# A change to a kernel

A Trainium2 kernel in Tile for eight cores. Each change is traced through the code before it is run; then its result is given, and at the end why.

## The inputs

From the reference program:

~~~python
kernel_name = 'mk_seq_postln_d2_jaxref_r4_0cb0ba'
~~~

The reference program's inputs, by name, type and shape, before any split over the cores:

~~~text
L0_attn_x: bfloat16 [8, 512, 256]
L0_attn_Wqkv: bfloat16 [256, 768]
L0_attn_bqkv: bfloat16 [768]
L0_attn_Wout: bfloat16 [256, 256]
L0_attn_bout: bfloat16 [256]
L0_ffn_base_W: bfloat16 [256, 256]
L0_ffn_base_b: bfloat16 [256]
L0_ffn_shared_A: bfloat16 [16, 256]
L0_ffn_shared_B: bfloat16 [256, 16]
L0_ffn_routed_A: bfloat16 [6, 16, 256]
L0_ffn_routed_B: bfloat16 [6, 256, 16]
L0_ffn_router_W: bfloat16 [6, 256]
L0_ffn_router_b: bfloat16 [6]
L1_attn_w_qkv: bfloat16 [256, 768]
L1_attn_w_proj: bfloat16 [256, 256]
L1_attn_b_proj: bfloat16 [256]
L1_ffn_router_w: bfloat16 [256, 8]
L1_ffn_router_b: bfloat16 [8]
L1_ffn_sw1: bfloat16 [256, 512]
L1_ffn_sb1: bfloat16 [512]
L1_ffn_sw2: bfloat16 [512, 256]
L1_ffn_sb2: bfloat16 [256]
L1_ffn_rw1: bfloat16 [8, 256, 512]
L1_ffn_rb1: bfloat16 [8, 512]
L1_ffn_rw2: bfloat16 [8, 512, 256]
L1_ffn_rb2: bfloat16 [8, 256]
~~~

## The kernel

This version passes the check below. Lines that stand in the diff are not repeated here, as marked.

~~~python
import contextlib
import numpy as np
import ml_dtypes
import concourse.bass as bass
from concourse import mybir
BF = mybir.dt.bfloat16
F32 = mybir.dt.float32
U32 = mybir.dt.uint32
ACT = mybir.ActivationFunctionType
ALU = mybir.AluOpType
AX = mybir.AxisListType
PSUM = bass.MemoryType.PSUM
bf16 = ml_dtypes.bfloat16
def input_shard_spec():
    return {"L0_attn_x": (("core_a", "core_b", "hbm"), None, None)}
def _split3(v):
    v = np.asarray(v, np.float64)
    a = v.astype(bf16).astype(np.float64)
    b = (v - a).astype(bf16).astype(np.float64)
    c = (v - a - b).astype(bf16).astype(np.float64)
    return a, b, c
def _consts():
    start = 2.0 ** (-(2.0 ** -1))
    slopes = np.asarray([start ** i for i in range(16)], np.float32).astype(np.float64)
    pos = np.arange(512)
    mv = np.stack([pos % 128, pos // 128 * 128, np.ones(512), np.ones(512)])
    st = np.zeros((4, 2, 4, 4, 32))
    for g in range(4):
        for h in range(4):
            a = _split3(4.0 * slopes[4 * g + h])
            for r in range(3):
                st[0, 0, g, h, 16 + r] = 1.0
                st[1, 0, g, h, 19 + r] = 1.0
                st[2, 0, g, h, 22 + r] = a[r]
                st[2, 0, g, h, 25 + r] = a[r]
                st[2, 1, g, h, 16 + r] = -a[r]
                st[2, 1, g, h, 19 + r] = -a[r]
                st[0, 1, g, h, 22 + r] = 1.0
                st[1, 1, g, h, 25 + r] = 1.0
    i = np.arange(128)
    ed = np.exp(-slopes[None, :, None] * np.abs(i[:, None, None] - i[None, None, :]))
# ... lines 42 to 51 stand in the diff
    return mv, st, ed, one, sgn
def kernel(tc, ins, outs):
    nc = tc.nc
    out = outs[0]
    V, S, G, T, D = nc.vector, nc.scalar, nc.gpsimd, nc.tensor, nc.sync
    mv_n, st_n, ed_n, one_n, sg_n = _consts()
    tmv = nc.inline_tensor(mv_n.astype(bf16), name="c_mv")
    tst = nc.inline_tensor(st_n.astype(bf16), name="c_st")
    ted = nc.inline_tensor(ed_n.astype(bf16), name="c_ed")
    ton = nc.inline_tensor(one_n.astype(bf16), name="c_on")
    misc = np.zeros((128, 16), np.float32)
    misc[:, 0:8] = np.arange(8)[None]
    misc[:, 8:9] = sg_n
# ... lines 65 to 71 stand in the diff
        ps = stk.enter_context(tc.tile_pool(name="ps", bufs=2, space=PSUM))
        xin = ins["L0_attn_x"].rearrange("b (t p) d -> p (b t) d", p=128)
        xs = cp.tile([128, 4, 256], BF, name="xs")
        D.dma_start(out=xs[:], in_=xin)
# ... lines 76 to 85 stand in the diff
        D.dma_start(out=cst[0:3, :, :, :, 0:16], in_=tst[0:3, :, :, :, 0:16])
        D.dma_start(out=cst[3:4, :, :, :, 0:16],
                    in_=ins["L0_attn_bqkv"][0:512].rearrange("(o a g h r) -> o a g h r", o=1, a=2, g=4, h=4))
        cmv = cp.tile([4, 512], BF, name="cmv")
        S.dma_start(out=cmv[:], in_=tmv[:, :])
        ms = cp.tile([128, 16], F32, name="ms")
        S.dma_start(out=ms[:], in_=tms[:, :])
        iota8, sgn, mhalf, epst = ms[:, 0:8], ms[:, 8:9], ms[:, 9:10], ms[:, 10:11]
        bv = cp.tile([128, 256], BF, name="bv")
        D.dma_start(out=bv[:], in_=ins["L0_attn_bqkv"][512:768].partition_broadcast(128))
# ... lines 96 to 107 stand in the diff
        G.memset(ra[:], 0.0)
        D.dma_start(out=ra[0:6, :], in_=ins["L0_ffn_router_W"][:, :])
        D.dma_start(out=ra[8:24, :], in_=ins["L0_ffn_shared_A"][:, :])
        D.dma_start(out=ra[24:120, :], in_=ins["L0_ffn_routed_A"].rearrange("e r d -> (e r) d"))
        rb = cp.tile([128, 2, 7, 16], BF, name="rb")
        D.dma_start(out=rb[:, :, 0, :], in_=ins["L0_ffn_shared_B"].rearrange("(k p) r -> p k r", p=128))
        for k in range(2):
            D.dma_start(out=rb[:, k, 1:7, :],
# ... lines 116 to 127 stand in the diff
        D.dma_start(out=wpj[:], in_=ins["L1_attn_w_proj"].rearrange("(k p) n -> p k n", p=128))
        bp = cp.tile([128, 256], BF, name="bp")
        D.dma_start(out=bp[:], in_=ins["L1_attn_b_proj"][:].partition_broadcast(128))
        rtw = cp.tile([128, 2, 8], BF, name="rtw")
        D.dma_start(out=rtw[:], in_=ins["L1_ffn_router_w"].rearrange("(k p) n -> p k n", p=128))
        r1 = cp.tile([36, 128], BF, name="r1")
        D.dma_start(out=r1[0:32, :], in_=ins["L1_ffn_rb1"].rearrange("e (h p) -> (e h) p", p=128))
        D.dma_start(out=r1[32:36, :], in_=ins["L1_ffn_sb1"].rearrange("(h p) -> h p", p=128))
        r2 = cp.tile([9, 256], BF, name="r2")
        D.dma_start(out=r2[0:8, :], in_=ins["L1_ffn_rb2"][:, :])
        D.dma_start(out=r2[8:9, :], in_=ins["L1_ffn_sb2"][None, :])
        ew1 = cp.tile([128, 9, 2, 512], BF, name="ew1")
        ew2 = cp.tile([128, 9, 4, 256], BF, name="ew2")
        for e in range(9):
            a = ins["L1_ffn_rw1"][e] if e < 8 else ins["L1_ffn_sw1"]
            b = ins["L1_ffn_rw2"][e] if e < 8 else ins["L1_ffn_sw2"]
            D.dma_start(out=ew1[:, e], in_=a.rearrange("(k p) n -> p k n", p=128))
            D.dma_start(out=ew2[:, e], in_=b.rearrange("(k p) n -> p k n", p=128))
        wqp = cp.tile([128, 2, 2, 4, 4, 32], BF, name="wqp")
        V.memset(wqp[:].rearrange("p a k g h r -> p (a k g h r)").bitcast(U32), 0)
# ... lines 148 to 154 stand in the diff
            t = mt(tag)[:].bitcast(BF)
            o = 0
            m = srcs[0].shape[1]
            for s_ in srcs:
                kk = s_.shape[0]
                T.transpose(t[0:m, o:o + kk], s_, ident[0:kk, 0:kk])
                o += kk
            i_ = t[0:m, 0:o]
            if len(dst.shape) == 3:
                i_ = i_.rearrange("p (a b) -> p a b", a=dst.shape[1])
            ecopy(eng, out=dst, in_=i_)
        xT = cp.tile([128, 2, 512], BF, name="xT")
        for k in range(2):
            tp(xT[:, k, :], [xs[:, t, 128 * k:128 * k + 128] for t in range(4)], (V, S)[k], ("o", "m")[k])
        for a in (1, 0):
            for k in range(2):
                ecopy((V, G)[a], out=wqp[:, a, k, :, :, 0:16],
                      in_=wqkv[:, k, 256 * a:256 * a + 256].rearrange("p (g h r) -> p g h r", g=4, h=4))
        qa = [cp.tile([128, 512], BF, name=f"qa{g}") for g in range(4)]
        km = [cp.tile([128, 512], BF, name=f"km{g}") for g in range(4)]
        kp = [cp.tile([128, 512], BF, name=f"kp{g}") for g in range(4)]
        def qkproj(g, first=False):
            for a, dst in ((1, km[g]), (0, qa[g])):
                p_ = mt("o" if first else "m")
                for k in range(2):
                    T.matmul(p_[:], lhsT=wqp[:, a, k, g].rearrange("p h r -> p (h r)"), rhs=xT[:, k, :],
                             start=(k == 0), stop=False)
                T.matmul(p_[:], lhsT=cst[:, a, g].rearrange("p h r -> p (h r)"), rhs=cmv[:], start=False, stop=True)
                ecopy(S if (first and a == 0) else V, out=dst[:], in_=p_[:])
                if a:
                    (V if first else G).tensor_scalar(out=kp[g][:], in0=dst[:], scalar1=sgn, scalar2=None, op0=ALU.mult)
        def vproj(J):
            p_ = mt("m")
            for k in range(2):
                T.matmul(p_[:, 0:256], lhsT=xT[:, k, 128 * J:128 * J + 128], rhs=wqkv[:, k, 512:768],
                         start=(k == 0), stop=(k == 1))
            V.tensor_tensor(out=vaug[:, J, :, 0:16], in0=p_[:, 0:256].rearrange("p (h r) -> p h r", r=16),
                            in1=bv[:].rearrange("p (h r) -> p h r", r=16), op=ALU.add)
        w0 = cp.tile([128, 2, 256], BF, name="w0")
        ra_t = cp.tile([128, 2, 120], BF, name="ra_t")
        rb_t = cp.tile([112, 256], BF, name="rb_t")
        b1t = cp.tile([128, 36], F32, name="b1t")
        def prep_late():
            for k in range(2):
                tp(w0[:, k, :], [bw[:, o, 128 * k:128 * k + 128] for o in range(2)], V)
# ... lines 200 to 265 stand in the diff
            ix = wp.tile([128, 8], U32, tag="ix", name="ix")
            xf = wp.tile([128, 2], F32, tag="xf", name="xf")
            mk = wp.tile([128, 8], F32, tag="mk", name="mk")
            e_ = wp.tile([128, 8], F32, tag="e_", name="e_")
            em = wp.tile([128, 8], F32, tag="em", name="em")
            s_ = wp.tile([128, 2], F32, tag="ssum", name="ssum")
            V.max(out=m8[:], in_=lg)
            V.tensor_scalar(out=nm[:], in0=m8[:, 0:1], scalar1=-1.0, scalar2=None, op0=ALU.mult)
            S.activation(out=e_[:], in_=lg, func=ACT.Exp, bias=nm[:], accum_out=s_[:, 0:1])
            V.max_index(out=ix[:], in_max=m8[:], in_values=lg)
            V.tensor_copy(out=xf[:], in_=ix[:, 0:2])
            V.tensor_scalar(out=mk[:], in0=iota8, scalar1=xf[:, 0:1], scalar2=None, op0=ALU.is_equal)
            V.scalar_tensor_tensor(out=mk[:], in0=iota8, scalar=xf[:, 1:2], in1=mk[:], op0=ALU.is_equal, op1=ALU.add)
# ... lines 279 to 306 stand in the diff
            G.memset(w7[:, 0:1], 1.0)
            V.scalar_tensor_tensor(out=rv[:], in0=s_[:, 0:1], scalar=1e-6, in1=s_[:, 1:2], op0=ALU.mult, op1=ALU.add)
            V.reciprocal(out=rv[:], in_=rv[:])
            V.tensor_scalar(out=w7[:, 1:7], in0=em[:, 0:6], scalar1=rv[:], scalar2=None, op0=ALU.mult)
# ... lines 311 to 393 stand in the diff
            G.tensor_copy(out=wtb[t][:, 0:8], in_=wts[t][:, 0:8])
# ... lines 395 to 413 stand in the diff
                y_ = mt("o")
                for i, t in enumerate(ts):
                    for b in range(4):
                        T.matmul(y_[:, 256 * i:256 * i + 256], lhsT=h_[:, b, 128 * i:128 * i + 128], rhs=ew2[:, e, b, :],
                                 start=(b == 0), stop=(b == 3 and e < 8))
                    if e == 8:
                        T.matmul(y_[:, 256 * i:256 * i + 256], lhsT=wT[t][:], rhs=r2[:], start=False, stop=True)
                for i, t in enumerate(ts):
                    yi = y_[:, 256 * i:256 * i + 256]
                    if e < 8:
                        V.scalar_tensor_tensor(out=acc[t][:], in0=yi, scalar=wts[t][:, e:e + 1],
                                               in1=(x3 if e == 0 else acc)[t][:], op0=ALU.mult, op1=ALU.add)
                    else:
                        V.tensor_tensor(out=acc[t][:], in0=yi, in1=acc[t][:], op=ALU.add)
            first(0)
            for e in range(9):
                if e < 8:
                    first(e + 1)
                if e == 0 and hook:
                    hook()
                second(e)
                if e == 4:
# ... lines 436 to 482 stand in the diff
~~~

## The check

Each version is built for the chip and then run in the instruction-level simulator with its race detector on. The run must end, and the outputs must be finite and agree with the reference within bounds. A version can fail by a data race, a semaphore race, a deadlock, NaN or inf, wrong values, a read of memory that it has not written, or a refusal by the build. The simulator fills memory that was never written with NaN and refuses most reads of bytes that still belong to an earlier tile. Tile gives a tile its slot at its first write; tiles of one tag take their slots in the order in which the code first writes them, while other ready work may be reordered; a deadlock over slots is found when the kernel is built.

## Change 1, to the kernel above

~~~diff
--- before.py
+++ after.py
@@ -42,10 +42,7 @@
     ident = np.eye(128)
     bd = np.kron(np.eye(8), np.ones((16, 16)))
     bdc = np.kron(np.eye(8), np.ones((16, 1)))
-    dsel = np.zeros((128, 4, 32))
-    for g in range(4):
-        dsel[:, g, g::4] = 1.0
-    one = np.concatenate([ident, bd, bdc, dsel.reshape(128, 128)], 1)
+    one = np.concatenate([ident, bd, bdc], 1)
     sgn = np.ones((128, 1))
     for h in range(4):
         sgn[32 * h + 16:32 * h + 32] = -1.0
@@ -65,7 +62,6 @@
     misc[:, 9] = -0.5
     misc[:, 10] = 1e-5
     tms = nc.inline_tensor(misc, name="c_ms")
-    padr = nc.inline_tensor(np.full((1, 2), -1e30).astype(bf16), name="c_pad")
     with contextlib.ExitStack() as stk:
         cp = stk.enter_context(tc.tile_pool(name="cp", bufs=1))
         wp = stk.enter_context(tc.tile_pool(name="wp", bufs=3))
@@ -76,10 +72,9 @@
         wqkv = cp.tile([128, 2, 768], BF, name="wqkv")
         wv_ = ins["L0_attn_Wqkv"].rearrange("(k p) n -> p k n", p=128)
         S.dma_start(out=wqkv[:, :, 0:512], in_=wv_[:, :, 0:512])
-        on = cp.tile([128, 392], BF, name="on")
+        on = cp.tile([128, 264], BF, name="on")
         D.dma_start(out=on[:], in_=ton[:, :])
         ident, bdm, bdc = on[:, 0:128], on[:, 128:256], on[:, 256:264]
-        dsel = on[:, 264:392].rearrange("p (g c) -> p g c", g=4)
         S.dma_start(out=wqkv[:, :, 512:768], in_=wv_[:, :, 512:768])
         cst = cp.tile([4, 2, 4, 4, 32], BF, name="cst")
         D.dma_start(out=cst[:, :, :, :, 16:32], in_=tst[:, :, :, :, 16:32])
@@ -96,12 +91,10 @@
         ed = cp.tile([128, 16, 128], BF, name="ed")
         for g in range(4):
             D.dma_start(out=ed[:, 4 * g:4 * g + 4, :], in_=ted[:, 4 * g:4 * g + 4, :])
-        wo = cp.tile([128, 4, 256], BF, name="wo")
-        G.memset(wo[:], 0.0)
-        wov = ins["L0_attn_Wout"].rearrange("(g h r) d -> h r g d", g=4, h=4)
-        for h in range(4):
-            D.dma_start(out=wo[32 * h:32 * h + 16, :, :], in_=wov[h])
-        D.dma_start(out=wo[16:17, 0, :], in_=ins["L0_attn_bout"][None, :])
+        wo = cp.tile([128, 2, 256], BF, name="wo")
+        D.dma_start(out=wo[:], in_=ins["L0_attn_Wout"].rearrange("(k p) n -> p k n", p=128))
+        bo = cp.tile([128, 256], BF, name="bo")
+        D.dma_start(out=bo[:], in_=ins["L0_attn_bout"][:].partition_broadcast(128))
         bw = cp.tile([128, 2, 256], BF, name="bw")
         D.dma_start(out=bw[:], in_=ins["L0_ffn_base_W"].rearrange("(k p) n -> p k n", p=128))
         ra = cp.tile([128, 256], BF, name="ra")
@@ -116,12 +109,10 @@
                         in_=ins["L0_ffn_routed_B"][:, 128 * k:128 * k + 128, :].rearrange("e p r -> p e r"))
         bb = cp.tile([128, 256], BF, name="bb")
         D.dma_start(out=bb[:], in_=ins["L0_ffn_base_b"][:].partition_broadcast(128))
-        rbi = cp.tile([1, 16], BF, name="rbi")
-        D.dma_start(out=rbi[:, 0:6], in_=ins["L0_ffn_router_b"][None, :])
-        D.dma_start(out=rbi[:, 6:8], in_=padr[:, :])
-        D.dma_start(out=rbi[:, 8:16], in_=ins["L1_ffn_router_b"][None, :])
-        onr = cp.tile([1, 128], BF, name="onr")
-        G.memset(onr[:], 1.0)
+        rbi = cp.tile([128, 16], BF, name="rbi")
+        G.memset(rbi[:], -1e30)
+        D.dma_start(out=rbi[:, 0:6], in_=ins["L0_ffn_router_b"][:].partition_broadcast(128))
+        D.dma_start(out=rbi[:, 8:16], in_=ins["L1_ffn_router_b"][:].partition_broadcast(128))
         w1 = cp.tile([128, 2, 768], BF, name="w1")
         D.dma_start(out=w1[:], in_=ins["L1_attn_w_qkv"].rearrange("(k p) n -> p k n", p=128))
         wpj = cp.tile([128, 2, 256], BF, name="wpj")
@@ -148,7 +139,7 @@
         vaug = cp.tile([128, 4, 16, 32], BF, name="vaug")
         G.memset(vaug[:], 1.0)
         def mt(tag="m"):
-            return ps.tile([128, 512], F32, tag=tag, name="mt_" + tag, bufs={"m": 1, "o": 2, "d": 1}.get(tag, 2))
+            return ps.tile([128, 512], F32, tag=tag, name="mt_" + tag, bufs=2)
         def ecopy(eng, **kw):
             (eng.copy if eng is S else eng.tensor_copy)(**kw)
         def tp(dst, srcs, eng, tag="m"):
@@ -200,66 +191,75 @@
                 tp(ra_t[:, k, :], [ra[0:120, 128 * k:128 * k + 128]], V)
             tp(rb_t[:], [rb[:, k].rearrange("p e r -> p (e r)") for k in range(2)], V)
             tp(b1t[:], [r1[0:36, :]], V)
-        att = cp.tile([128, 4, 512], BF, name="att")
-        units = [(qq, g, pp) for qq in range(4) for g in range(4) for pp in range(2)]
+        attok = [cp.tile([128, 16, 16], BF, name=f"attok{t}") for t in range(4)]
+        dens = cp.tile([128, 4, 16], F32, name="dens")
+        units = [(qq, g, jp) for q0 in (0, 2) for g in range(4) for qq in (q0, q0 + 1) for jp in range(2)]
         ptiles, otiles = {}, {}
         def emit_s(u):
-            qq, g, pp = u
-            s_ = ps.tile([128, 2, 4, 128], F32, tag="s", name="s", bufs=2)
+            qq, g, jp = u
+            s_ = ps.tile([128, 2, 2, 2, 128], F32, tag="s", name="s", bufs=2)
             qs = slice(128 * qq, 128 * qq + 128)
-            for J in range(4):
+            for jj in range(2):
+                J = 2 * jp + jj
                 ks = slice(128 * J, 128 * J + 128)
-                for hh in range(2):
-                    r = 32 * (2 * pp + hh)
-                    n = 16 if J == qq else 32
-                    kk = km if J <= qq else kp
-                    T.matmul(s_[:, hh, J, :], lhsT=kk[g][r:r + n, ks], rhs=qa[g][r:r + n, qs], start=True, stop=True)
-            p_ = wp.tile([128, 2, 4, 128], BF, tag="p", name="p", bufs=4)
+                n = 16 if J == qq else 32
+                kk = km if J <= qq else kp
+                for h in (0, 2, 1, 3):
+                    T.matmul(s_[:, h // 2, jj, h % 2, :], lhsT=kk[g][32 * h:32 * h + n, ks],
+                             rhs=qa[g][32 * h:32 * h + n, qs], start=True, stop=True)
+            p_ = wp.tile([128, 2, 2, 2, 128], BF, tag="p", name="p", bufs=5)
             S.activation(out=p_[:], in_=s_[:], func=ACT.Exp, scale=0.25)
-            h0 = 4 * g + 2 * pp
-            eng = G if u != units[-1] else V
-            eng.tensor_tensor(out=p_[:, :, qq, :], in0=p_[:, :, qq, :], in1=ed[:, h0:h0 + 2, :], op=ALU.mult)
+            if qq // 2 == jp:
+                eng = G if u not in units[-4:] else V
+                pd = p_[:, :, qq % 2, :, :]
+                eng.tensor_tensor(out=pd, in0=pd,
+                                  in1=ed[:, 4 * g:4 * g + 4, :].rearrange("p (a b) q -> p a b q", a=2), op=ALU.mult)
             ptiles[u] = p_
         def emit_pv(u):
-            qq, g, pp = u
+            qq, g, jp = u
             if qq not in otiles:
-                otiles[qq] = (mt("o"), mt("d"))
-            o_, d_ = otiles[qq]
+                otiles[qq] = mt("o")
+            o_ = otiles[qq]
             p_ = ptiles.pop(u)
-            Js = [J for J in range(4) if J != qq] + [qq]
-            for n, J in enumerate(Js):
-                for hh in range(2):
-                    h = 2 * pp + hh
+            for jj in ((1, 0) if (qq // 2 == jp and qq % 2 == 0) else (0, 1)):
+                J = 2 * jp + jj
+                for h in range(4):
+                    if jp == 0:
+                        st = jj == (1 if (qq == 0) else 0)
+                        sp = False
+                    else:
+                        st = False
+                        sp = jj == (0 if (qq == 2) else 1)
                     T.matmul(o_[32 * h:32 * h + 32, 128 * g:128 * g + 128], lhsT=vaug[:, J, 4 * g + h, :],
-                             rhs=p_[:, hh, J, :], start=(n == 0), stop=(n == 3), tile_position=(0, 32 * h))
-            for n, J in enumerate(Js):
-                for hh in range(2):
-                    h = 2 * pp + hh
-                    T.matmul(d_[32 * h:32 * h + 32, 0:128], lhsT=dsel[:, g, :],
-                             rhs=p_[:, hh, J, :], start=(g == 0 and n == 0), stop=(g == 3 and n == 3),
-                             tile_position=(0, 32 * h))
-        def norm(qq):
-            o_, d_ = otiles.pop(qq)
-            rc = wp.tile([128, 128], F32, tag="rc", name="rc")
-            rbc = wp.tile([128, 4, 128], F32, tag="rbc", name="rbc")
-            V.reciprocal(out=rc[:], in_=d_[:, 0:128])
-            for g in range(4):
-                V.stream_shuffle(out=rbc[:, g, :], in_=rc[:], mask=[g] * 32)
-            V.tensor_tensor(out=att[:, :, 128 * qq:128 * qq + 128], in0=o_[:].rearrange("p (g q) -> p g q", g=4),
-                            in1=rbc[:], op=ALU.mult)
-        def layernorm(r_, dst, fast):
+                             rhs=p_[:, h // 2, jj, h % 2, :], start=st, stop=sp, tile_position=(0, 32 * h))
+        def norm(qq, gp, fast):
+            o_ = otiles[qq]
+            oe = wp.tile([128, 256], BF, tag="oe", name="oe")
+            ecopy(S if fast else V, out=oe[:], in_=o_[:, 256 * gp:256 * gp + 256])
+            t_ = mt("m")[:].bitcast(BF)
+            for i in range(2):
+                T.transpose(t_[:, 128 * i:128 * i + 128], oe[:, 128 * i:128 * i + 128], ident)
+            tv = t_[:, 0:256].rearrange("p (h c) -> p h c", c=32)
+            rc = wp.tile([128, 8], F32, tag="rcn", name="rcn")
+            V.reciprocal(out=rc[:], in_=tv[:, :, 16])
+            V.tensor_tensor(out=attok[qq][:, 8 * gp:8 * gp + 8, :], in0=tv[:, :, 0:16],
+                            in1=rc[:].unsqueeze(2).broadcast_to([128, 8, 16]), op=ALU.mult)
+            V.tensor_copy(out=dens[:, qq, 8 * gp:8 * gp + 8], in_=tv[:, :, 16])
+        def stats(r_, shift=None):
             bs = wp.tile([128, 6], F32, tag="bs", name="bs")
             mv = wp.tile([128, 2], F32, tag="mv", name="mv")
-            rs = wp.tile([128, 1], F32, tag="rs", name="rs")
+            rs = wp.tile([128, 1], F32, tag="rs", name="rs", bufs=5)
             V.bn_stats(out=bs[:], in_=r_)
             V.bn_aggr(out=mv[:], in_=bs[:])
-            if fast:
-                S.activation(out=rs[:], in_=mv[:, 1:2], func=ACT.Ln, bias=epst)
-                S.activation(out=rs[:], in_=rs[:], func=ACT.Exp, scale=-0.5)
-            else:
-                G.tensor_tensor(out=rs[:], in0=mv[:, 1:2], in1=epst, op=ALU.add)
-                G.tensor_tensor(out=rs[:], in0=rs[:], in1=mhalf, op=ALU.pow)
+            G.tensor_scalar(out=rs[:], in0=mv[:, 1:2], scalar1=1e-5, scalar2=-0.5, op0=ALU.add, op1=ALU.pow)
+            return mv, rs
+        def layernorm(r_, dst):
+            mv, rs = stats(r_)
             V.tensor_scalar(out=dst, in0=r_, scalar1=mv[:, 0:1], scalar2=rs[:], op0=ALU.subtract, op1=ALU.mult)
+        def center(r_, dst):
+            mv, rs = stats(r_)
+            V.tensor_scalar(out=dst, in0=r_, scalar1=mv[:, 0:1], scalar2=None, op0=ALU.subtract)
+            return rs
         def top2(lg):
             m8 = wp.tile([128, 8], F32, tag="m8", name="m8")
             nm = wp.tile([128, 1], F32, tag="nm", name="nm")
@@ -279,28 +279,34 @@
             V.scalar_tensor_tensor(out=em[:], in0=e_[:], scalar=1.0, in1=mk[:], op0=ALU.mult, op1=ALU.mult,
                                    accum_out=s_[:, 1:2])
             return em, s_
-        def bigs(name):
-            return [cp.tile([128, 256], BF, name=f"{name}_{t}") for t in range(4)], \
-                   [cp.tile([128, 2, 128], BF, name=f"{name}T_{t}") for t in range(4)]
-        x1, x1T = bigs("x1")
-        x2, x2T = bigs("x2")
+        x2 = [cp.tile([128, 256], BF, name=f"x2_{t}") for t in range(4)]
         x3 = [cp.tile([128, 256], BF, name=f"x3_{t}") for t in range(4)]
         x3T = [cp.tile([128, 2, 256], BF, name=f"x3T_{h}") for h in range(2)]
+        xsb = cp.tile([128, 4, 256], F32, name="xsb")
+        x2b = [cp.tile([128, 256], F32, name=f"x2b_{t}") for t in range(4)]
+        kq = [cp.tile([128, 512], BF, name=f"kq{t}") for t in range(4)]
+        qT = [cp.tile([128, 2, 128], BF, name=f"qT{t}") for t in range(4)]
+        va = [cp.tile([128, 2, 129], BF, name=f"va{t}") for t in range(4)]
         def l0_tail(t, fast):
-            ts = slice(128 * t, 128 * t + 128)
-            tags = ["o", "s2", "m", "o"] if fast else ["m"] * 4
+            ev = S if fast else V
+            aT = wp.tile([128, 2, 128], BF, tag="aT", name="aT")
+            tp(aT[:], [attok[t][:, 8 * k:8 * k + 8, :].rearrange("p h c -> p (h c)") for k in range(2)], ev, "m")
             p_ = mt("m")
-            for g in range(4):
-                T.matmul(p_[:, 0:256], lhsT=att[:, g, ts], rhs=wo[:, g, :], start=(g == 0), stop=(g == 3))
+            for k in range(2):
+                T.matmul(p_[:, 0:256], lhsT=aT[:, k, :], rhs=wo[:, k, :], start=(k == 0), stop=(k == 1))
             rr = wp.tile([128, 256], F32, tag="rr", name="rr")
-            V.tensor_tensor(out=rr[:], in0=p_[:, 0:256], in1=xs[:, t, :], op=ALU.add)
-            layernorm(rr[:], x1[t][:], fast)
-            tp(x1T[t][:], [x1[t][:, 128 * k:128 * k + 128] for k in range(2)], V, "o" if fast else "m")
-            pr = mt("m")
-            for k in range(2):
-                T.matmul(pr[:, 0:120], lhsT=x1T[t][:, k, :], rhs=ra_t[:, k, :], start=(k == 0), stop=False)
-            T.matmul(pr[:, 0:8], lhsT=onr[:], rhs=rbi[:, 0:8], start=False, stop=True)
-            em, s_ = top2(pr[:, 0:8])
+            V.tensor_tensor(out=rr[:], in0=p_[:, 0:256], in1=xsb[:, t, :], op=ALU.add)
+            xc = wp.tile([128, 256], BF, tag="xc", name="xc")
+            rs = center(rr[:], xc[:])
+            xcT = wp.tile([128, 2, 128], BF, tag="xcT", name="xcT")
+            tp(xcT[:], [xc[:, 128 * k:128 * k + 128] for k in range(2)], ev, "m")
+            pr = mt("o" if fast else "m")
+            for k in range(2):
+                T.matmul(pr[:, 0:120], lhsT=xcT[:, k, :], rhs=ra_t[:, k, :], start=(k == 0), stop=(k == 1))
+            p2 = mt("m")
+            lg = wp.tile([128, 8], F32, tag="lg", name="lg")
+            V.scalar_tensor_tensor(out=lg[:], in0=pr[:, 0:8], scalar=rs[:], in1=rbi[:, 0:8], op0=ALU.mult, op1=ALU.add)
+            em, s_ = top2(lg[:])
             hs = wp.tile([128, 112], BF, tag="hs", name="hs")
             rv = wp.tile([128, 1], F32, tag="rv", name="rv")
             w7 = wp.tile([128, 7], F32, tag="w7", name="w7")
@@ -311,83 +317,97 @@
             V.tensor_tensor(out=hs[:].rearrange("p (e r) -> p e r", r=16),
                             in0=pr[:, 8:120].rearrange("p (e r) -> p e r", r=16),
                             in1=w7[:].unsqueeze(2).broadcast_to([128, 7, 16]), op=ALU.mult)
+            hT = wp.tile([112, 128], BF, tag="hT", name="hT")
+            tp(hT[:], [hs[:]], ev, "o" if fast else "m")
+            for k in range(2):
+                T.matmul(p2[:, 0:256], lhsT=xcT[:, k, :], rhs=w0[:, k, :], start=(k == 0), stop=False)
+            for k in range(2):
+                T.matmul(p2[:, 128 * k:128 * k + 128], lhsT=xcT[:, k, :], rhs=ident, start=False, stop=False)
+            T.matmul(p2[:, 0:256], lhsT=hT[:], rhs=rb_t[:], start=False, stop=True)
             r2_ = wp.tile([128, 256], F32, tag="rr", name="rr2")
-            G.tensor_tensor(out=r2_[:], in0=x1[t][:], in1=bb[:], op=ALU.add)
-            hT = wp.tile([112, 128], BF, tag="hT", name="hT")
-            tp(hT[:], [hs[:]], V, "o" if fast else "m")
-            p2 = mt("m")
-            for k in range(2):
-                T.matmul(p2[:, 0:256], lhsT=x1T[t][:, k, :], rhs=w0[:, k, :], start=(k == 0), stop=False)
-            T.matmul(p2[:, 0:256], lhsT=hT[:], rhs=rb_t[:], start=False, stop=True)
-            V.tensor_tensor(out=r2_[:], in0=p2[:, 0:256], in1=r2_[:], op=ALU.add)
-            layernorm(r2_[:], x2[t][:], fast)
-            tp(x2T[t][:], [x2[t][:, 128 * k:128 * k + 128] for k in range(2)], V, "o" if fast else "m")
-        kq = [cp.tile([128, 512], BF, name=f"kq{t}") for t in range(4)]
-        va = [cp.tile([128, 2, 129], BF, name=f"va{t}") for t in range(4)]
+            V.scalar_tensor_tensor(out=r2_[:], in0=p2[:, 0:256], scalar=rs[:], in1=bb[:], op0=ALU.mult, op1=ALU.add)
+            yc = wp.tile([128, 256], BF, tag="xc", name="yc")
+            rs2 = center(r2_[:], yc[:])
+            ycT = wp.tile([128, 2, 128], BF, tag="xcT", name="ycT")
+            tp(ycT[:], [yc[:, 128 * k:128 * k + 128] for k in range(2)], ev, "m")
+            pk = mt("m")
+            for k in range(2):
+                T.matmul(pk[:, 256:512], lhsT=ycT[:, k, :], rhs=w1[:, k, 256:512], start=(k == 0), stop=(k == 1))
+            pv = mt("o" if fast else "m")
+            for k in range(2):
+                T.matmul(pv[:, 0:256], lhsT=ycT[:, k, :], rhs=w1[:, k, 512:768], start=(k == 0), stop=(k == 1))
+            for k in range(2):
+                T.matmul(pk[:, 0:256], lhsT=ycT[:, k, :], rhs=w1[:, k, 0:256], start=(k == 0), stop=(k == 1))
+            a_ = wp.tile([128, 512], F32, tag="ea", name="ea")
+            b_ = wp.tile([128, 512], F32, tag="eb", name="eb")
+            for c in ((slice(256, 512), slice(0, 256)) if fast else (slice(0, 512),)):
+                V.tensor_scalar(out=a_[:, c], in0=pk[:, c], scalar1=rs2[:], scalar2=0.0, op0=ALU.mult, op1=ALU.min)
+                S.activation(out=b_[:, c], in_=a_[:, c], func=ACT.Exp)
+                if fast:
+                    S.activation(out=a_[:, c], in_=pk[:, c], func=ACT.Relu, scale=rs2[:])
+                else:
+                    V.tensor_scalar(out=a_[:, c], in0=pk[:, c], scalar1=rs2[:], scalar2=0.0, op0=ALU.mult, op1=ALU.max)
+                V.tensor_tensor(out=kq[t][:, c], in0=a_[:, c], in1=b_[:, c], op=ALU.add)
+                if c.start:
+                    V.tensor_scalar(out=va[t][:, :, 0:128], in0=pv[:, 0:256].rearrange("p (f c) -> p f c", f=2),
+                                    scalar1=rs2[:], scalar2=None, op0=ALU.mult)
+            if not fast:
+                V.tensor_scalar(out=va[t][:, :, 0:128], in0=pv[:, 0:256].rearrange("p (f c) -> p f c", f=2),
+                                scalar1=rs2[:], scalar2=None, op0=ALU.mult)
+            tp(qT[t][:], [kq[t][:, 128 * k:128 * k + 128] for k in range(2)], ev, "m")
+            G.tensor_scalar(out=x2b[t][:], in0=yc[:], scalar1=rs2[:], scalar2=None, op0=ALU.mult)
+            G.tensor_tensor(out=x2b[t][:], in0=x2b[t][:], in1=bp[:], op=ALU.add)
         for t in range(4):
             G.memset(va[t][:], 1.0)
-        def l1_kvq(t, fast):
-            p_ = mt("m")
-            for k in range(2):
-                T.matmul(p_[:, 0:256], lhsT=x2T[t][:, k, :], rhs=w1[:, k, 256:512], start=(k == 0), stop=(k == 1))
+        kvm = cp.tile([128, 2, 136], BF, name="kvm")
+        kvp = {}
+        def l1_kv(ts_, first, last):
+            if first:
+                kvp[0] = ps.tile([128, 2, 512], F32, tag="s", name="kvp", bufs=2)
+            p_ = kvp[0]
             for f in range(2):
-                for k in range(2):
-                    T.matmul(p_[:, 256 + 128 * f:384 + 128 * f], lhsT=w1[:, k, 128 * f:128 * f + 128],
-                             rhs=x2T[t][:, k, :], start=(k == 0), stop=(k == 1))
-            a_ = wp.tile([128, 512], F32, tag="ea", name="ea")
-            b_ = wp.tile([128, 512], F32, tag="eb", name="eb")
-            S.activation(out=a_[:], in_=p_[:], func=ACT.Relu, scale=-1.0)
-            S.activation(out=b_[:], in_=a_[:], func=ACT.Exp, scale=-1.0)
-            V.scalar_tensor_tensor(out=kq[t][:], in0=p_[:], scalar=0.0, in1=b_[:], op0=ALU.max, op1=ALU.add)
-            pv = mt("o" if fast else "m")
-            for k in range(2):
-                T.matmul(pv[:, 0:256], lhsT=x2T[t][:, k, :], rhs=w1[:, k, 512:768], start=(k == 0), stop=(k == 1))
-            V.tensor_copy(out=va[t][:, :, 0:128], in_=pv[:, 0:256].rearrange("p (f c) -> p f c", f=2))
-        kvm = cp.tile([128, 2, 136], BF, name="kvm")
-        def l1_kv():
-            for f in range(2):
-                p_ = mt(("o", "m")[f])
-                for t in range(4):
-                    T.matmul(p_[:, 0:129], lhsT=kq[t][:, 128 * f:128 * f + 128], rhs=va[t][:, f, :],
-                             start=(t == 0), stop=(t == 3))
-                V.tensor_scalar(out=kvm[:, f, 128:136], in0=bdc, scalar1=p_[:, 128:129], scalar2=None, op0=ALU.mult)
-                V.tensor_tensor(out=kvm[:, f, 0:128], in0=p_[:, 0:128], in1=bdm, op=ALU.mult)
+                for t in ts_:
+                    T.matmul(p_[:, f, 0:129], lhsT=kq[t][:, 256 + 128 * f:384 + 128 * f], rhs=va[t][:, f, :],
+                             start=(first and t == ts_[0]), stop=(last and t == ts_[-1]))
+            if last:
+                for f in range(2):
+                    V.tensor_scalar(out=kvm[:, f, 128:136], in0=bdc, scalar1=p_[:, f, 128:129], scalar2=None,
+                                    op0=ALU.mult)
+                    V.tensor_tensor(out=kvm[:, f, 0:128], in0=p_[:, f, 0:128], in1=bdm, op=ALU.mult)
         wts = [cp.tile([128, 9], F32, name=f"wts{t}") for t in range(4)]
         wtb = [cp.tile([128, 9], BF, name=f"wtb{t}") for t in range(4)]
         wT = [cp.tile([9, 128], BF, name=f"wT{t}") for t in range(4)]
         for t in range(4):
             G.memset(wtb[t][:], 1.0)
-        def l1_tail(t, fast=True):
-            yp = ps.tile([128, 2, 4, 128], F32, tag="s", name="yp", bufs=2)
+        def l1_tail(t):
+            yp = mt("o")
             for f in range(2):
-                T.matmul(yp[:, 0].rearrange("p a b -> p (a b)")[:, 136 * f:136 * f + 136], lhsT=kq[t][:, 256 + 128 * f:384 + 128 * f],
-                         rhs=kvm[:, f, :], start=True, stop=True)
-            ypv = yp[:, 0].rearrange("p a b -> p (a b)")[:, 0:272].rearrange("p (f c) -> p f c", f=2)
+                T.matmul(yp[:, 136 * f:136 * f + 136], lhsT=qT[t][:, f, :], rhs=kvm[:, f, :], start=True, stop=True)
+            ypv = yp[:, 0:272].rearrange("p (f c) -> p f c", f=2)
             rc = wp.tile([128, 2, 8], F32, tag="rcy", name="rcy")
             V.reciprocal(out=rc[:], in_=ypv[:, :, 128:136])
             y_ = wp.tile([128, 256], BF, tag="y_", name="y_")
-            for f in range(2):
-                V.tensor_tensor(out=y_[:, 128 * f:128 * f + 128].rearrange("p (h e) -> p h e", e=16),
-                                in0=ypv[:, f, 0:128].rearrange("p (h e) -> p h e", e=16),
-                                in1=rc[:, f].unsqueeze(2).broadcast_to([128, 8, 16]), op=ALU.mult)
+            V.tensor_tensor(out=y_[:].rearrange("p (f h e) -> p f h e", f=2, e=16),
+                            in0=ypv[:, :, 0:128].rearrange("p f (h e) -> p f h e", e=16),
+                            in1=rc[:].unsqueeze(3).broadcast_to([128, 2, 8, 16]), op=ALU.mult)
             yT = wp.tile([128, 2, 128], BF, tag="yT", name="yT")
-            tp(yT[:], [y_[:, 128 * k:128 * k + 128] for k in range(2)], S, "o")
+            tp(yT[:], [y_[:, 128 * k:128 * k + 128] for k in range(2)], S, "m")
+            p_ = mt("o")
+            for k in range(2):
+                T.matmul(p_[:, 0:256], lhsT=yT[:, k, :], rhs=wpj[:, k, :], start=(k == 0), stop=(k == 1))
             rr = wp.tile([128, 256], F32, tag="rr", name="rr3")
-            G.tensor_tensor(out=rr[:], in0=x2[t][:], in1=bp[:], op=ALU.add)
-            p_ = mt("o")
-            for k in range(2):
-                T.matmul(p_[:, 0:256], lhsT=yT[:, k, :], rhs=wpj[:, k, :], start=(k == 0), stop=(k == 1))
-            V.tensor_tensor(out=rr[:], in0=p_[:, 0:256], in1=rr[:], op=ALU.add)
-            layernorm(rr[:], x3[t][:], fast)
+            V.tensor_tensor(out=rr[:], in0=p_[:, 0:256], in1=x2b[t][:], op=ALU.add)
+            layernorm(rr[:], x3[t][:])
             tp(x3T[t // 2][:, :, 128 * (t % 2):128 * (t % 2) + 128],
                [x3[t][:, 128 * k:128 * k + 128] for k in range(2)], S, "m")
         def router1(t):
             xt = x3T[t // 2][:, :, 128 * (t % 2):128 * (t % 2) + 128]
-            pr = mt("d")
-            for k in range(2):
-                T.matmul(pr[:, 0:8], lhsT=xt[:, k, :], rhs=rtw[:, k, :], start=(k == 0), stop=False)
-            T.matmul(pr[:, 0:8], lhsT=onr[:], rhs=rbi[:, 8:16], start=False, stop=True)
-            em, s_ = top2(pr[:, 0:8])
+            pr = mt("o")
+            for k in range(2):
+                T.matmul(pr[:, 0:8], lhsT=xt[:, k, :], rhs=rtw[:, k, :], start=(k == 0), stop=(k == 1))
+            lg = wp.tile([128, 8], F32, tag="lg", name="lg1")
+            V.tensor_tensor(out=lg[:], in0=pr[:, 0:8], in1=rbi[:, 8:16], op=ALU.add)
+            em, s_ = top2(lg[:])
             rv = wp.tile([128, 1], F32, tag="rv", name="rv1")
             V.reciprocal(out=rv[:], in_=s_[:, 0:1])
             V.tensor_scalar(out=wts[t][:, 0:8], in0=em[:], scalar1=rv[:], scalar2=None, op0=ALU.mult)
@@ -395,19 +415,20 @@
         acc = [cp.tile([128, 256], F32, name=f"acc{t}") for t in range(4)]
         every = [cp.tile([128, 8, 256], BF, name=f"every{t}") for t in range(4)]
         fin = [cp.tile([128, 256], BF, name=f"fin{t}") for t in range(4)]
-        def moe(qh, hook=None):
-            ts = (2 * qh, 2 * qh + 1)
+        def moe(ts, hook=None):
+            nt = len(ts)
+            N = 128 * nt
+            xq = x3T[ts[0] // 2][:, :, 128 * (ts[0] % 2):128 * (ts[0] % 2) + N]
             hb = {}
             def first(e):
-                s_ = ps.tile([128, 2, 4, 128], F32, tag="s", name="sh", bufs=2)
-                s4 = s_[:].rearrange("p a b c -> p (a b c)").rearrange("p (b n) -> p b n", b=4)
-                h_ = wp.tile([128, 4, 256], BF, tag="h", name="h")
+                s_ = ps.tile([128, 4, N], F32, tag="s", name="sh", bufs=2)
+                h_ = wp.tile([128, 4, N], BF, tag="h", name="h")
                 for b in range(4):
                     for k in range(2):
-                        T.matmul(s4[:, b, :], lhsT=ew1[:, e, k, 128 * b:128 * b + 128],
-                                 rhs=x3T[qh][:, k, :], start=(k == 0), stop=(k == 1))
+                        T.matmul(s_[:, b, :], lhsT=ew1[:, e, k, 128 * b:128 * b + 128],
+                                 rhs=xq[:, k, :], start=(k == 0), stop=(k == 1))
                 for b in range(4):
-                    S.activation(out=h_[:, b, :], in_=s4[:, b, :], func=ACT.Gelu, bias=b1t[:, 4 * e + b:4 * e + b + 1])
+                    S.activation(out=h_[:, b, :], in_=s_[:, b, :], func=ACT.Gelu, bias=b1t[:, 4 * e + b:4 * e + b + 1])
                 hb[e] = h_
             def second(e):
                 h_ = hb.pop(e)
@@ -436,47 +457,47 @@
                     for t in ts:
                         tp(wT[t][:], [wtb[t][:]], V, "m")
             for t in ts:
-                layernorm(acc[t][:], fin[t][:], False)
+                layernorm(acc[t][:], fin[t][:])
         qkproj(0, True)
+        G.tensor_tensor(out=xsb[:], in0=xs[:], in1=bo[:].unsqueeze(1).broadcast_to([128, 4, 256]), op=ALU.add)
         pend = []
+        def pv_next():
+            v = pend.pop(0)
+            emit_pv(v)
+            qq, g, jp = v
+            if jp == 1 and g % 2 == 1:
+                norm(qq, g // 2, qq == 3 and g == 3)
         for n, u in enumerate(units):
             emit_s(u)
-            if n < 4:
-                vproj(n)
-            if n in (0, 2, 4):
-                qkproj(n // 2 + 1)
+            if n < 2:
+                vproj(2 * n)
+                vproj(2 * n + 1)
+            if n in (1, 5, 9):
+                qkproj(n // 4 + 1)
             pend.append(u)
-            if len(pend) > 1 and n >= 4:
-                while len(pend) > 1:
-                    v = pend.pop(0)
-                    emit_pv(v)
-                    if v[1] == 3 and v[2] == 1:
-                        norm(v[0])
-            if n == 8:
+            if n >= 3:
+                while len(pend) > (2 if n < 28 else 1):
+                    pv_next()
+            if n == 11:
                 prep_late()
-            if n in (11, 19, 27):
-                l0_tail(n // 8 - 1, False)
-                l1_kvq(n // 8 - 1, False)
-        emit_pv(pend.pop(0))
-        norm(3)
+            if n in (18, 23, 30):
+                l0_tail({18: 0, 23: 1, 30: 2}[n], False)
+        while pend:
+            pv_next()
+        l1_kv((0, 1, 2), True, False)
         l0_tail(3, True)
-        l1_kvq(3, True)
-        l1_kv()
-        l1_tail(0)
-        l1_tail(1)
-        router1(0)
-        router1(1)
-        l1_tail(2)
-        l1_tail(3)
-        router1(2)
-        router1(3)
+        l1_kv((3,), False, True)
+        for t in range(4):
+            l1_tail(t)
+        for t in range(4):
+            router1(t)
         ov = out.rearrange("r (t p) d -> p r t d", p=128)
         with tc.collective(replica_groups=[list(range(8))], shared_outs=[e[:] for e in every], sems=4) as cc:
-            for qh in range(2):
-                moe(qh)
-                for t in (2 * qh, 2 * qh + 1):
+            for ts in ((0, 1), (2,), (3,)):
+                moe(ts)
+                for t in ts:
                     cc.remote_dma_broadcast_einops(every[t][:], fin[t][:], remote_sem=cc.sems[t],
                                                    repeat="R p d -> S p R d")
-                for t in (2 * qh, 2 * qh + 1):
+                for t in ts:
                     cc.wait_inc(cc.sems[t], 16, acquire=[every[t][:]])
                     (D if t % 2 else S).dma_start(out=ov[:, :, t, :], in_=every[t][:])
~~~

### Trace

1. The diff, hunk by hunk.
   - `_consts` drops `dsel`, so `on` shrinks from 392 to 264 columns. `padr` is gone.
   - `wo` becomes [128,2,256]. `bo`, a [128,16] `rbi` and `xsb` are added. `onr` is gone.
   - `mt` gives every tag two buffers, and tag `d` is gone.
   - `emit_s` and `emit_pv` are rebuilt around all four heads of a group and two key blocks, and `norm` around a pair of groups. `att` becomes `attok`.
   - `layernorm` is split into `stats`, `layernorm` and `center`, with `pow` in one GpSimd instruction.
   - `l0_tail` absorbs `l1_kvq` and works on centred, unscaled data. `l1_kv` accumulates in a tile of tag `s` over two calls.
   - `moe` takes a tuple of tiles. The main loop has a new schedule.

2. PSUM space. Tag `m` has 2 banks and `o` has 2. Tag `s` holds 1024 fp32, which is 4096 bytes or 2 banks, times 2 buffers, so 4. The total is 8 of 8. `kvp` [128,2,512] and `sh` [128,4,256] also take 4096 bytes. It fits.

3. Constants and names. `one` has 128+128+8 = 264 columns, matching `on`. The printed lines keep no reader of `dsel`, `onr`, `att`, `x1T` or `x2T`. `rbi` is memset to -1e30, then columns 0:6 and 8:16 are loaded; columns 6:8 stay as the pad. Rows 6 and 7 of `ra` are zero from `G.memset(ra[:], 0.0)`, so logits 6 and 7 are -1e30. Closed.

4. `emit_s`: which bank and which rows of the array does each matmul use? The tile is `[128, 2, 2, 2, 128]`, written at `s_[:, h // 2, jj, h % 2, :]`. One step of the first free index is 2*2*128 = 512 fp32, exactly one bank. So heads 0 and 1 write bank 0 of the slot, and heads 2 and 3 write bank 1.
   The operands are `kk[g][32 * h:32 * h + n, ks]` and `qa[g][32 * h:32 * h + n, qs]` with n = 16 or 32. The contraction therefore sits on row tile 32h: rows 0, 32, 64, 96 for h = 0, 1, 2, 3.

5. First trip, u = (0,0,0). With jj=0, J=0, n=16 the issue order is h=0 (row tile 0, bank 0, columns 0:128), h=2 (row tile 64, bank 1), h=1 (row tile 32, bank 0, columns 128:256), h=3 (row tile 96, bank 1). Then jj=1, J=1, n=32 gives h=0 into bank 0, columns 256:384, and so on. A middle trip, u = (1,2,0), and the last, u = (3,3,1), give the same bank and row pairs, because neither depends on qq, g or jp.

6. Are h=0 and h=1 ordered in time? They use disjoint row tiles. The Trainium skill's TensorE page says matmuls on distinct row groups run concurrently, starting about 4 ns apart. With N=128 the stream lasts about 53 ns warm, so h=1, two issues later, starts while h=0 is still writing. The order `(0, 2, 1, 3)` puts only one matmul on another row tile between them, and that one overlaps both.
   No engine reads between them, so no semaphore falls there: both are TensorE writes to one tile, kept only in queue order. The columns are disjoint, but the skill's PSUM page counts a collision by bank and quadrant. M=128 makes both outputs cover all four quadrants. That page states that two TensorE writes from different row tiles of one tiling mode into one bank × quadrant raise the collision error.

7. Was this avoided before? The removed line wrote `s_[:, hh, J, :]` with rows `32 * (2 * pp + hh)`. There hh chose both the bank and the row tile, so each bank of a slot saw a single row tile. Reuse of the slot waited for the Exp to read it. The new layout loses that property. This is a finding: an unordered pair of PSUM writes in the first unit.

8. `emit_pv` flags. For qq=0, jp=0 the order is jj=1, 0 and `st` is true at jj=1. For qq=1, 2, 3 with jp=0 the order is 0, 1 and `st` is true at 0. At jp=1 `sp` falls on the last jj: 0 for qq=2, 1 otherwise. For one qq the groups g finish before g+1 starts, so a cleared bit spoils nothing. Here K=128 and the outputs lie in separate quadrants: column tiles, which may share a bank.

9. Values in `norm`. Transposing `oe` puts head 8gp+4i+h at `tv[:, 4i+h, :]`. Column 16 is the sum from the ones in `vaug`. `attok` is head-major, 16 wide, matching `wo` as "(k p) n". `dens` is written and not read in the printed lines, which is harmless.

10. Schedule. `qkproj(1)`, `(2)` and `(3)` come at n=1, 5, 9, before units 4, 8, 12. All `vproj` calls are issued by n=1, and the first PV is at n=3. `l0_tail(0)` at n=18 needs unit 13, with PV done through unit 16. `l0_tail(1)` at 23 needs unit 15. `l0_tail(2)` at 30 needs unit 29; the limit of 1 from n=28 has popped it. Five `p` buffers cover four pending units.

11. Slots. `otiles[2]` and `otiles[3]` replace 0 and 1 after their last `norm`, so two `o` slots suffice. In `l0_tail` with `fast` False, `pk` and `pv` hold both `m` slots; the `qT` transpose comes after their readers. `kvp` holds one `s` slot over `l0_tail(3)`, which uses only `m` and `o`. No cycle appears.

12. Algebra in `l0_tail`. `xc` times `rs` is the normalised row; logits, `p2` with its identity matmuls, and k, q, v are each scaled by `rs` or `rs2` on evacuation. `kq` holds q in 0:256 and k in 256:512, as `l1_kv` and `qT` read them. `kvp` has one f per bank, so the group left open across calls is not cleared by the other f.

13. `moe`. For `ts=(3,)`, `xq` is `x3T[1][:, :, 128:256]`, N=128, and four groups run in turn in one bank with K=128. The printed sends and waits still use one semaphore per tile. The lines at `e == 4` carry no weight here.

14. Weighing. Values, slots and schedule close. What remains open is step 6: in every unit, starting with the first, two row tiles write one bank with nothing ordering them. Whether the detector follows TensorE against itself is the main uncertainty. The forecast is a PSUM bank conflict, reported as a data race.

Verdict before the run: it fails with a data race (chance of passing: 36 in 100).

### Result

The version was refused by the build.

~~~text
AssertionError: tensor_scalar on nc.gpsimd: op0=add and op1=pow must each be one of bypass, add, subtract, mult, max, min, is_equal, is_gt, is_ge, is_le, is_lt, the Pool engine's TENSOR_SCALAR op set (neuron-cc: NCC_IXCG966 "Instruction engine check failed (Pool)"; a bit-vector op pair is a Vector-engine-only form there, NCC_IBIR766). not_equal and the bit-vector ops run on nc.vector.tensor_scalar; divide, pow, mod and abs_max on neither engine's tensor_scalar
~~~

## Why change 1 failed

Another version passed the same check. Against the failing version (the hunks that bear on the fault; 2 others are left out):

~~~diff
--- before.py
+++ after.py
@@ -193,45 +193,36 @@
             tp(b1t[:], [r1[0:36, :]], V)
         attok = [cp.tile([128, 16, 16], BF, name=f"attok{t}") for t in range(4)]
         dens = cp.tile([128, 4, 16], F32, name="dens")
-        units = [(qq, g, jp) for q0 in (0, 2) for g in range(4) for qq in (q0, q0 + 1) for jp in range(2)]
+        units = [(qq, g, pp) for g in range(4) for qq in (0, 1) for pp in range(2)] + \
+            [(qq, g, pp) for qq in (2, 3) for g in range(4) for pp in range(2)]
         ptiles, otiles = {}, {}
         def emit_s(u):
-            qq, g, jp = u
-            s_ = ps.tile([128, 2, 2, 2, 128], F32, tag="s", name="s", bufs=2)
+            qq, g, pp = u
+            s_ = ps.tile([128, 2, 4, 128], F32, tag="s", name="s", bufs=2)
             qs = slice(128 * qq, 128 * qq + 128)
-            for jj in range(2):
-                J = 2 * jp + jj
+            for J in range(4):
                 ks = slice(128 * J, 128 * J + 128)
                 n = 16 if J == qq else 32
                 kk = km if J <= qq else kp
-                for h in (0, 2, 1, 3):
-                    T.matmul(s_[:, h // 2, jj, h % 2, :], lhsT=kk[g][32 * h:32 * h + n, ks],
-                             rhs=qa[g][32 * h:32 * h + n, qs], start=True, stop=True)
-            p_ = wp.tile([128, 2, 2, 2, 128], BF, tag="p", name="p", bufs=5)
+                for hh in range(2):
+                    r = 32 * (2 * pp + hh)
+                    T.matmul(s_[:, hh, J, :], lhsT=kk[g][r:r + n, ks], rhs=qa[g][r:r + n, qs], start=True, stop=True)
+            p_ = wp.tile([128, 2, 4, 128], BF, tag="p", name="p", bufs=6)
             S.activation(out=p_[:], in_=s_[:], func=ACT.Exp, scale=0.25)
-            if qq // 2 == jp:
-                eng = G if u not in units[-4:] else V
-                pd = p_[:, :, qq % 2, :, :]
-                eng.tensor_tensor(out=pd, in0=pd,
-                                  in1=ed[:, 4 * g:4 * g + 4, :].rearrange("p (a b) q -> p a b q", a=2), op=ALU.mult)
+            h0 = 4 * g + 2 * pp
+            eng = G if u not in units[-3:] else V
+            eng.tensor_tensor(out=p_[:, :, qq, :], in0=p_[:, :, qq, :], in1=ed[:, h0:h0 + 2, :], op=ALU.mult)
             ptiles[u] = p_
-        def emit_pv(u):
-            qq, g, jp = u
+        def emit_pv(qq, g):
             if qq not in otiles:
                 otiles[qq] = mt("o")
             o_ = otiles[qq]
-            p_ = ptiles.pop(u)
-            for jj in ((1, 0) if (qq // 2 == jp and qq % 2 == 0) else (0, 1)):
-                J = 2 * jp + jj
+            pp_ = [ptiles.pop((qq, g, pp)) for pp in range(2)]
+            Js = [J for J in range(4) if J != qq] + [qq]
+            for n, J in enumerate(Js):
                 for h in range(4):
-                    if jp == 0:
-                        st = jj == (1 if (qq == 0) else 0)
-                        sp = False
-                    else:
-                        st = False
-                        sp = jj == (0 if (qq == 2) else 1)
                     T.matmul(o_[32 * h:32 * h + 32, 128 * g:128 * g + 128], lhsT=vaug[:, J, 4 * g + h, :],
-                             rhs=p_[:, h // 2, jj, h % 2, :], start=st, stop=sp, tile_position=(0, 32 * h))
+                             rhs=pp_[h // 2][:, h % 2, J, :], start=(n == 0), stop=(n == 3), tile_position=(0, 32 * h))
         def norm(qq, gp, fast):
             o_ = otiles[qq]
             oe = wp.tile([128, 256], BF, tag="oe", name="oe")
@@ -251,7 +242,8 @@
             rs = wp.tile([128, 1], F32, tag="rs", name="rs", bufs=5)
             V.bn_stats(out=bs[:], in_=r_)
             V.bn_aggr(out=mv[:], in_=bs[:])
-            G.tensor_scalar(out=rs[:], in0=mv[:, 1:2], scalar1=1e-5, scalar2=-0.5, op0=ALU.add, op1=ALU.pow)
+            V.tensor_scalar(out=rs[:], in0=mv[:, 1:2], scalar1=1e-5, scalar2=None, op0=ALU.add)
+            G.tensor_tensor(out=rs[:], in0=rs[:], in1=mhalf, op=ALU.pow)
             return mv, rs
         def layernorm(r_, dst):
             mv, rs = stats(r_)
~~~

The cause is one instruction in the new `stats` helper: `G.tensor_scalar(out=rs[:], in0=mv[:, 1:2], scalar1=1e-5, scalar2=-0.5, op0=ALU.add, op1=ALU.pow)`. Its two operations match the message's `op0=add and op1=pow`, and no other printed GpSimd `tensor_scalar` uses that pair.

The deciding rule comes from the message: Pool's `tensor_scalar` accepts only a listed set of operations, `pow` is not in it, and neither engine's `tensor_scalar` takes `pow`.

By the printed schedule the first call is likely `center(rr[:], xc[:])` inside `l0_tail(0, False)`, at `n` 18. The assertion stops the build there.

Before the change, the slow path of `layernorm` did the same arithmetic as two GpSimd `tensor_tensor` instructions, `op=ALU.add` with `epst` and `op=ALU.pow` with `mhalf`. Being `tensor_tensor`, they fell outside this rule. Its fast path used `ACT.Ln` and `ACT.Exp`.

The repair puts the addition in `V.tensor_scalar(... scalar2=None, op0=ALU.add)` and the power in `G.tensor_tensor(out=rs[:], in0=rs[:], in1=mhalf, op=ALU.pow)`. Column 9 of `ms` is -0.5, so the value is still (variance + 1e-5) to the power -0.5. The illegal form is gone, so this cures the fault.

On a chip. The build refuses this version, so no program exists and nothing reaches a chip.

The trace in hindsight. Step 1 recorded "`pow` in one GpSimd instruction", but no later step took it up. Step 12 accepted `rs` as a scale and never asked whether the instruction producing it was legal. The diff gave the cue: two `tensor_tensor` instructions with tensor operands were folded into one `tensor_scalar` with immediates, a different instruction with its own operation set. That set itself is printed in the message.

Steps 4 to 7 describe a real pattern: heads 0 and 1 use different row tiles and write one bank, which the Trainium skill's PSUM page calls a collision. It was not met first, because the build stopped; whether the detector would report it was not tested. The passing version does not have it: `s_[:, hh, J, :]` with `r = 32 * (2 * pp + hh)` gives each bank of a score tile one row tile. Step 14's "Values, slots and schedule close" left out whether each engine accepts the operations of its instructions. Its forecast and the verdict, a data race, were wrong: the result is a refusal by the build, for a cause that no step weighed.

To carry over. When a change folds `tensor_tensor` instructions into one `tensor_scalar`, check both operations against that instruction's own set on that engine; here `pow` was accepted by GpSimd `tensor_tensor` but by neither engine's `tensor_scalar`.
